# A change to a kernel

A Trainium2 kernel in raw Bass. Each change is traced through the code before it is run; then its result is given, and at the end why.

## The inputs

The reference program's inputs, by name, type and shape:

~~~text
x: float32 [1, 1024, 128]
ctx_1024: float32 [1, 6404, 128]
L0_attn_qkv_w: float32 [128, 384]
L0_attn_qkv_b: float32 [384]
L0_attn_proj_w: float32 [128, 128]
L0_attn_proj_b: float32 [128]
L0_ffn_gate_w: float32 [8, 128]
L0_ffn_w13_weight: float32 [8, 512, 128]
L0_ffn_w2_weight: float32 [8, 128, 256]
~~~

## The kernel

This version passes the check below. Parts that the changes do not touch are left out, as marked.

~~~python
import concourse.bass as bass
from concourse import mybir
from contextlib import ExitStack
P = 128
N = 1024
C = 128
H = 16
D = C // H
F = 6404
NE = 8
INTER = 256
TB = N // P
HALF = N // 2
HB = TB // 2
EPS = 1e-5
SCALE = float(D) ** -0.5
PARTS = 3
PAIRS = PARTS * D
MROW = PARTS * PAIRS
ONES = 0x3F803F80
GH = 4
NG = H // GH
VW = 32
KB = N // P
UNITS = 2 * NG
STEPS = UNITS * KB
UT = GH * HB
LEAD = 4
MAX_TILES = UNITS * UT
FB = F // P
FR = F - FB * P
CTX_CHUNKS = -(-(FB + 1) // 4)
CTX_EARLY = 5
ROWS_EARLY = 8
CTX_LOADS = 5
XJ = FB + 1
XA = 2 * XJ
NEWTON = 3
LAG = 4
WT_CHUNKS = NE + NE // 2
PROJ = (54, 9)
ACC = XJ + LAG
WT_FIRST, WT_EVERY = 14, 6
def max_tiles_at(n):
    first = UT + LEAD + 2 * n
    return range(min(first, MAX_TILES), min(first + 2, MAX_TILES))
def max_tile_of(t):
    u, i = divmod(t, UT)
    half, g = divmod(u, NG)
    return u, GH * g + i // HB, HB * half + i % HB
def context_chunk(c):
    blocks = range(4 * c, min(4 * c + 4, FB + 1))
    return blocks, 4 * c * P, min(4 * P, F - 4 * c * P)
def last_in_bank(bank):
    last = CTX_CHUNKS + GH * STEPS - 1
    return last - (last - bank) % 3
def row_chunk_at(k):
    c = ROWS_EARLY + k // 4
    return c if c < CTX_CHUNKS else None
def weight_chunk_at(k):
    w = (k - WT_FIRST) // WT_EVERY
    return w if k >= WT_FIRST and (k - WT_FIRST) % WT_EVERY == 0 and w < WT_CHUNKS else None
def build(nc, x, ctx, qkv_w, qkv_b, proj_w, proj_b, gate_w, w13, w2, out, kept_k, kept_q):
# ... lines 64 to 68 left out
    ALU = mybir.AluOpType
    ACT = mybir.ActivationFunctionType
    AX = mybir.AxisListType
    stack = ExitStack()
    with stack:
        def sb(name, shape, dt, scope=stack):
            return scope.enter_context(nc.sbuf_tensor(name, shape, dt))
        def sem(name):
            return stack.enter_context(nc.semaphore(name))
        ident = sb("ident", [P, P], f32)
        x_rows = sb("x_rows", [P, TB, C], f32)
        pre_norm = sb("pre_norm", [P, TB, C], f32)
        gate_T = sb("gate_T", [P, NE], f32)
        lt4 = sb("lt4", [P, 4, 4], f32)
        lt8 = sb("lt8", [P, NE, NE], f32)
        stats = sb("stats", [P, HB, 6], f32)
        mean_var = sb("mean_var", [P, HB, 2], f32)
        norm_s = sb("norm_s", [P, 4, HB], f32)
        whole = ExitStack()
        ctx_rows = sb("ctx_rows", [P, FB, C], f32, whole)
        ctx_rest = sb("ctx_rest", [FR, C], f32, whole)
        whole.close()
        ctx_lo = sb("ctx_lo", [P, FB, C], f32r)
        rest_lo = sb("rest_lo", [FR, C], f32r)
        ctx_T_hi = sb("ctx_T_hi", [P, F], f32r)
        ctx_T_lo = sb("ctx_T_lo", [P, F], f32r)
        early = ExitStack()
        stage = sb("stage", [P, 2, 512], f32, early)
        early.close()
        acc_T = sb("acc_T", [P, 2, HALF], f32)
        recip = sb("recip", [P, 2, HB * GH], f32)
        first = ExitStack()
        x1a_T_hi = sb("x1a_T_hi", [P, HALF], f32r, first)
        x1a_T_lo = sb("x1a_T_lo", [P, HALF], f32r, first)
        first.close()
        x2_T = sb("x2_T", [P, 2, HALF], f32)
        att = ExitStack()
        q_stack = sb("q_stack", [P, 2, H, HALF], bf16, att)
        k_stack = sb("k_stack", [P, H, N], bf16, att)
        v_strip = sb("v_strip", [P, KB, H, VW], f32, att)
        att_rows = sb("att_rows", [P, TB, C], f32, att)
# ... lines 110 to 148 left out
        combine = sb("combine", [P, TB, NE], f32, experts_only)
# ... lines 150 to 152 left out
        w13_rows_b = sb("w13_rows_b", [P, 2 * NE, C], f32, rows_a_end)
        rows_a_end.close()
        x2_T_hi = sb("x2_T_hi", [P, 2, HALF], f32r, rows_only)
        x2_T_lo = sb("x2_T_lo", [P, 2, HALF], f32r, rows_only)
        rows_only.close()
        w2_rows = sb("w2_rows", [P, NE, INTER], f32, experts_only)
        experts_only.close()
        x1_T_hi = (x1a_T_hi, x1b_T_hi)
        x1_T_lo = (x1a_T_lo, x1b_T_lo)
        psum = stack.enter_context(nc.psum_tensor("psum", [P, 8, 512], f32))
        def pair_of_banks(n):
            b = 2 * (n % 2)
            return psum[:, b:b + 2, :].rearrange("p b c -> p (b c)")
        def score_bank(n):
            return psum[:, 4 + n % 3, :]
        pv_bank = psum[:, 7, :]
        acc_banks = (psum[:, 7, :], psum[:, 3, :])
        weight_bank = psum[:, 1, :]
        gate_up_banks = (psum[:, 4:6, :], psum[:, 6:8, :])
        down_banks = (psum[:, 1, :], psum[:, 3, :])
        x_here = sem("x_here")
        wqkv_here = sem("wqkv_here")
        proj_here = sem("proj_here")
        ctx_here = [sem(f"ctx_here{n}") for n in range(CTX_LOADS)]
        ctx_rest_here = sem("ctx_rest_here")
        experts_here = [sem(f"experts_here{n}") for n in range(3)]
        ident_made = sem("ident_made")
        strips_set = sem("strips_set")
        masks_made = sem("masks_made")
        pre_bias = sem("pre_bias")
        stack_set = sem("stack_set")
        x_T_half = sem("x_T_half")
        k_made = sem("k_made")
        q_made = sem("q_made")
        k_kept = sem("k_kept")
        q_kept = [sem(f"q_kept{half}") for half in range(2)]
        stacked = [sem(f"stacked{n}") for n in range(3)]
        vec_ready = sem("vec_ready")
        vec_free = sem("vec_free")
        chain = sem("chain")
        pool_chain = sem("pool_chain")
        m_made = sem("m_made")
        m_rows = sem("m_rows")
        score_ready = sem("score_ready")
        score_done = sem("score_done")
        ctx_split = sem("ctx_split")
        pv_done = sem("pv_done")
        pv_taken = sem("pv_taken")
        o_read = sem("o_read")
        xa_ready = sem("xa_ready")
        xa_gelu = sem("xa_gelu")
        xa_hid = sem("xa_hid")
        xa_high = sem("xa_high")
        xa_low = (sem("xa_low_even"), sem("xa_low_odd"))
        xa_summed = sem("xa_summed")
        rows_high = sem("rows_high")
        rows_low = sem("rows_low")
        wt_ready = sem("wt_ready")
        wt_taken = sem("wt_taken")
        wt_split = sem("wt_split")
        acc_taken = sem("acc_taken")
        x2_split = sem("x2_split")
        shifted = sem("shifted")
        exp_ready = sem("exp_ready")
        gate_ready = sem("gate_ready")
        up_ready = sem("up_ready")
        moe_silu = sem("moe_silu")
        moe_act = sem("moe_act")
        down_ready = sem("down_ready")
        down_taken = sem("down_taken")
        normed = sem("normed")
        stored = sem("stored")
        block = stack.enter_context(nc.Block())
        @block.sync
        def _(sp):
            def stack_k(heads, n):
                sp.wait_ge(stack_set, 2 * n + 1)
                sp.wait_ge(k_kept, 16 * PARTS)
                src = kept_k.rearrange("j d h t -> (j d) h t")[:, heads, :].rearrange("r h t -> r (h t)")
                src = src.unsqueeze(0).broadcast_to([PARTS] + list(src.shape))
                sp.dma_start(k_stack[0:MROW, heads, :].rearrange("r h t -> r (h t)"), src).then_inc(stacked[n], 16)
            def stack_q(half, heads, n):
                sp.wait_ge(stack_set, 2 * n + 2 if n < 2 else 5)
                sp.wait_ge(q_kept[half], 16 * PARTS)
                for a in range(PARTS):
                    src = kept_q[half, a][:, heads, :].rearrange("d h t -> d (h t)")
                    src = src.unsqueeze(0).broadcast_to([PARTS] + list(src.shape))
                    sp.dma_start(q_stack[PAIRS * a:PAIRS * (a + 1), half, heads, :].rearrange("r h t -> r (h t)"),
                                 src).then_inc(stacked[n], 16)
# ... lines 242 to 289 left out
            sp.wait_ge(stored, 32)
        @block.gpsimd
        def _(pool):
            links = [0]
            def link(ins):
                links[0] += 1
                ins.then_inc(pool_chain, 1)
                pool.wait_ge(pool_chain, links[0])
            link(nc.gpsimd.memset(ident[:, :], 0.0))
            nc.gpsimd.affine_select(out=ident[:, :], in_=ident[:, :], compare_op=ALU.not_equal, fill=1.0, base=0,
                                    pattern=[[-1, P]], channel_multiplier=1).then_inc(ident_made, 1)
            pool.wait_ge(ident_made, 1)
            first, later = slice(0, GH), slice(GH, H)
            nc.gpsimd.memset(k_stack[64:P, first, :].bitcast(u32), ONES).then_inc(stack_set, 1)
            nc.gpsimd.memset(q_stack[64:P, 0, first, :].bitcast(u32), 0).then_inc(stack_set, 1)
            nc.gpsimd.memset(k_stack[64:P, later, :].bitcast(u32), ONES).then_inc(stack_set, 1)
            nc.gpsimd.memset(q_stack[64:P, 0, later, :].bitcast(u32), 0).then_inc(stack_set, 1)
            nc.gpsimd.memset(q_stack[64:P, 1, :, :].bitcast(u32), 0).then_inc(stack_set, 1)
            pool.wait_ge(stack_set, 5)
            for c in range(CTX_CHUNKS):
                _, col, width = context_chunk(c)
                pool.wait_ge(score_done, c + 1)
                nc.gpsimd.tensor_tensor(ctx_T_lo[:, col:col + width], stage[:, c % 2, 0:width],
                                        ctx_T_hi[:, col:col + width].bitcast(f32), ALU.subtract).then_inc(ctx_split, 1)
            pool.wait_ge(x_here, 16)
            pool.wait_ge(proj_here, 48)
            nc.gpsimd.tensor_tensor(pre_norm[:, :, :], x_rows[:, :, :],
                                    bias_p[:, :].unsqueeze(1).broadcast_to([P, TB, C]), ALU.add).then_inc(pre_bias, 1)
            for mask, n in ((lt4, 4), (lt8, NE)):
                link(nc.gpsimd.memset(mask[:, :, :], 1.0))
                nc.gpsimd.affine_select(out=mask[:, :, :], in_=mask[:, :, :], compare_op=ALU.is_ge, fill=0.0, base=-1,
                                        pattern=[[1, n], [-1, n]], channel_multiplier=0).then_inc(masks_made, 1)
            def high_rows(c):
                blocks, _, _ = context_chunk(c)
                whole = slice(blocks[0], min(blocks[-1] + 1, FB))
                nc.gpsimd.tensor_copy(ctx_hi[:, whole, :], ctx_rows[:, whole, :]).then_inc(rows_high, 1)
                pool.wait_ge(rows_high, c + 1)
            def low_rows(c):
                blocks, _, _ = context_chunk(c)
                whole = slice(blocks[0], min(blocks[-1] + 1, FB))
                low = nc.gpsimd.tensor_tensor(ctx_lo[:, whole, :], ctx_rows[:, whole, :],
                                              ctx_hi[:, whole, :].bitcast(f32), ALU.subtract)
                if blocks[-1] == FB:
                    link(low)
                    link(nc.gpsimd.tensor_copy(ctx_hi[0:FR, FB, :], ctx_rest[:, :]))
                    low = nc.gpsimd.tensor_tensor(rest_lo[:, :], ctx_rest[:, :],
                                                  ctx_hi[0:FR, FB, :].bitcast(f32), ALU.subtract)
                low.then_inc(rows_low, 1)
                pool.wait_ge(rows_low, c + 1)
            pool.wait_ge(score_ready, CTX_CHUNKS + GH * STEPS // 2)
            for c in range(ROWS_EARLY):
                high_rows(c)
                low_rows(c)
            pool.wait_ge(score_ready, CTX_CHUNKS + GH * STEPS)
            for k in range(XA):
                if k % 2 == 1:
                    rows = FR if k % XJ == FB else P
                    pool.wait_ge(xa_high, k + 1)
                    nc.gpsimd.tensor_tensor(hid_lo[0:rows, k % 4, :], hid[0:rows, k % 3, :],
                                            hid_hi[0:rows, k % 4, :].bitcast(f32), ALU.subtract).then_inc(xa_low[1], 1)
                    pool.wait_ge(xa_low[1], k // 2 + 1)
                c = row_chunk_at(k)
                if c is not None and k % 4 == 0:
# ... lines 353 to 355 left out
        @block.scalar
        def _(sc):
            sc.wait_ge(vec_ready, 1)
            nc.scalar.copy(x_T[:, HALF:N], pair_of_banks(0)[:, HALF:N]).then_inc(x_T_half, 1)
            sc.wait_ge(wqkv_here, 48)
            for n, (parts, made, w) in enumerate(((k_parts, k_made, 1), (q_parts, q_made, 0))):
                sc.wait_ge(vec_ready, n + 2)
                nc.scalar.activation(parts[:, 0, :], pair_of_banks(n + 1), ACT.Identity,
                                     bias=bias_col[:, w:w + 1]).then_inc(made, 1)
            for n, (parts, made, left) in enumerate(((k_parts, k_made, k_rest[:, :]), (q_parts, q_made, q_rest))):
                sc.wait_ge(vec_free, n + 2)
                nc.scalar.copy(parts[:, 1, :], left).then_inc(made, 1)
            def take_context(c):
                _, col, width = context_chunk(c)
                sc.wait_ge(score_ready, c + 1)
                nc.scalar.copy(ctx_T_hi[:, col:col + width], score_bank(c)[:, 0:width])
                if c >= 2:
                    sc.wait_ge(ctx_split, c - 1)
                nc.scalar.copy(stage[:, c % 2, 0:width], score_bank(c)[:, 0:width]).then_inc(score_done, 1)
            for c in range(CTX_CHUNKS):
                take_context(c)
            def take_pv(u):
                sc.wait_ge(pv_done, KB * (u + 1))
                if u >= 2:
                    sc.wait_ge(o_read, u - 1)
                nc.scalar.copy(o_T[:, u % 2, :], pv_bank).then_inc(pv_taken, 1)
            for n in range(STEPS):
                for hh in range(GH):
                    i = CTX_CHUNKS + GH * n + hh
                    sc.wait_ge(score_ready, i + 1)
                    if n >= 2 and hh == 0:
                        sc.wait_ge(pv_done, n - 1)
                    nc.scalar.activation(probs[:, n % 2, hh, :], score_bank(i), ACT.Exp, scale=SCALE).then_inc(score_done, 1)
                if n and n % KB == 0:
                    take_pv(n // KB - 1)
            def high(k):
                rows = FR if k % XJ == FB else P
                sc.wait_ge(xa_hid, k + 1)
                if k >= 4:
                    sc.wait_ge(xa_summed, k - 3)
                nc.scalar.copy(hid_hi[0:rows, k % 4, :], hid[0:rows, k % 3, :]).then_inc(xa_high, 1)
            def take_acc(th):
                sc.wait_ge(xa_summed, XJ * (th + 1))
                nc.scalar.copy(acc_T[:, th, :], acc_banks[th]).then_inc(acc_taken, 1)
            def router_exp(th):
                sc.wait_ge(shifted, th + 1)
                nc.scalar.activation(router[:, 1, :, :], router[:, 0, :, :], ACT.Exp).then_inc(exp_ready, 1)
            for k in range(XA):
                rows = FR if k % XJ == FB else P
                sc.wait_ge(xa_ready, k + 1)
                if k >= 2:
                    sc.wait_ge(xa_hid, k - 1)
                nc.scalar.activation(gelu[0:rows, k % 2, :], score_bank(k)[0:rows, :], ACT.Gelu_apprx_tanh).then_inc(xa_gelu, 1)
                if k == 1:
                    take_pv(UNITS - 1)
# ... lines 411 to 413 left out
                if w is not None:
                    sc.wait_ge(wt_ready, w + 1)
                    dst, at = (w13_T_hi, w) if w < NE else (w2_T, w - NE)
                    nc.scalar.copy(dst[:, 512 * at:512 * (at + 1)], weight_bank).then_inc(wt_taken, 1)
                if k == ACC:
                    take_acc(0)
# ... lines 420 to 423 left out
            for u in range(4 * NE):
                sc.wait_ge(gate_ready, u + 1)
                if u >= 3:
                    sc.wait_ge(moe_act, u - 2)
                nc.scalar.activation(silu[:, u % 3, :], gate_up_banks[u % 2][:, 0, :], ACT.Silu).then_inc(moe_silu, 1)
                if u == 11:
                    router_exp(1)
        @block.tensor
        def _(pe):
            mm = nc.tensor.matmul
            jobs = [0]
            def vec_slot():
                n = jobs[0]
                jobs[0] += 1
                if n >= 2:
                    pe.wait_ge(vec_free, n - 1)
                return pair_of_banks(n)
            def half_transposes(slot, src, th):
                for b in range(HB):
                    last = nc.tensor.transpose(slot[:, P * b:P * (b + 1)], src[:, HB * th + b, :], ident[:, :])
                last.then_inc(vec_ready, 1)
# ... lines 445 to 463 left out
            def context_transposes(c):
# ... lines 465 to 470 left out
                if c >= 3:
                    pe.wait_ge(score_done, c - 2)
                bank = score_bank(c)
                for n, j in enumerate(blocks):
# ... lines 475 to 479 left out
            def max_tile(t):
                _, h, tb = max_tile_of(t)
                half, b = divmod(tb, HB)
                slot = vec_slot()
                for n in range(2):
                    last = mm(slot[:, HALF * n:HALF * (n + 1)], q_stack[:, half, h, P * b:P * (b + 1)],
                              k_stack[:, h, HALF * n:HALF * (n + 1)], start=True, stop=True)
                last.then_inc(vec_ready, 1)
            def max_rows(u, behind=0):
                slot = vec_slot()
                pe.wait_ge(vec_free, jobs[0] - 1 - behind)
                nc.tensor.transpose(slot[0:UT, 0:P], neg_max[:, u, :], ident[:, :]).then_inc(vec_ready, 1)
            def attend_rows(u):
                slot = vec_slot()
                pe.wait_ge(pv_taken, u + 1)
                for b in range(HB):
                    last = nc.tensor.transpose(slot[:, P * b:P * (b + 1)], o_T[:, u % 2, P * b:P * (b + 1)], ident[:, :])
                last.then_inc(vec_ready, 1)
            def scores(n, hh):
                u, kb = divmod(n, KB)
                half, g = divmod(u, NG)
                i = CTX_CHUNKS + GH * n + hh
                h = GH * g + hh
                pe.wait_ge(score_done, i - 2)
                mm(score_bank(i), k_stack[:, h, P * kb:P * (kb + 1)], q_stack[:, half, h, :],
                   start=True, stop=True).then_inc(score_ready, 1)
            def weighted_sums(n):
                u, kb = divmod(n, KB)
                g = u % NG
                if kb == 0 and n:
                    pe.wait_ge(pv_taken, u)
                pe.wait_ge(score_done, CTX_CHUNKS + GH * (n + 1))
                for hh in range(GH):
                    last = mm(pv_bank[VW * hh:VW * (hh + 1), :], v_strip[:, kb, GH * g + hh, :], probs[:, n % 2, hh, :],
                              start=(kb == 0), stop=(kb == KB - 1))
                last.then_inc(pv_done, 1)
            def attended_T(th):
                slot = vec_slot()
                pe.wait_ge(vec_free, jobs[0] - 1)
                half_transposes(slot, att_rows, th)
            def project(th):
                slot = vec_slot()
                pe.wait_ge(vec_free, jobs[0] - 1)
                pe.wait_ge(proj_here, 48)
                for b in range(HB):
                    last = mm(slot[:, C * b:C * (b + 1)], att_T[:, P * b:P * (b + 1)], wproj[:, :], start=True, stop=True)
                last.then_inc(vec_ready, 1)
            def rows_to_T(th, norms):
                slot = vec_slot()
                pe.wait_ge(normed, norms)
                half_transposes(slot, x_rows, th)
# ... lines 531 to 567 left out
            def cross(k):
# ... lines 569 to 574 left out
                else:
                    pe.wait_ge(score_done, last_in_bank(k % 3) + 1)
                bank = score_bank(k)[0:rows, :]
                cs = slice(P * j, P * j + rows)
                mm(bank, ctx_T_hi[:, cs], x1_T_hi[th][:, :], start=True, stop=False)
                mm(bank, ctx_T_hi[:, cs], x1_T_lo[th][:, :], start=False, stop=False)
                mm(bank, ctx_T_lo[:, cs], x1_T_hi[th][:, :], start=False, stop=True).then_inc(xa_ready, 1)
            def cross_sum(k):
                th, j = divmod(k, XJ)
                rows = FR if j == FB else P
                if k < XJ and j % 4 == 0:
                    pe.wait_ge(rows_low, j // 4 + 1)
                pe.wait_ge(xa_low[k % 2], k // 2 + 1)
                hi = ctx_hi[0:rows, j, :]
                lo = rest_lo[:, :] if j == FB else ctx_lo[:, j, :]
                mm(acc_banks[th], hi, hid_hi[0:rows, k % 4, :], start=(j == 0), stop=False)
                mm(acc_banks[th], lo, hid_hi[0:rows, k % 4, :], start=False, stop=False)
                mm(acc_banks[th], hi, hid_lo[0:rows, k % 4, :], start=False, stop=(j == FB)).then_inc(xa_summed, 1)
            def weight_transposes(w):
                if w % 4 == 0:
# ... lines 595 to 605 left out
            def crossed_rows(th):
                slot = vec_slot()
                pe.wait_ge(acc_taken, th + 1)
                for b in range(HB):
                    last = nc.tensor.transpose(slot[:, P * b:P * (b + 1)], acc_T[:, th, P * b:P * (b + 1)], ident[:, :])
                last.then_inc(vec_ready, 1)
            def router_logits(th):
                slot = vec_slot()
                pe.wait_ge(x2_split, th + 1)
                for b in range(HB):
                    last = mm(slot[:, NE * b:NE * (b + 1)], x2_T[:, th, P * b:P * (b + 1)], gate_T[:, :], start=True, stop=True)
                last.then_inc(vec_ready, 1)
            pe.wait_ge(ctx_split, CTX_CHUNKS)
            for k in range(XA + LAG):
                if k < XA:
                    cross(k)
                if k == 0:
                    weighted_sums(STEPS - 1)
                if k == PROJ[1] - 3:
                    attend_rows(UNITS - 1)
                if k == LAG:
                    pe.wait_ge(pv_taken, UNITS)
                if k == PROJ[1]:
                    attended_T(1)
                if k == PROJ[1] + 3:
                    project(1)
                if k == PROJ[1] + 12:
                    rows_to_T(1, 2)
                    x1_jobs.append(jobs[0])
                w = weight_chunk_at(k)
                if w is not None:
                    weight_transposes(w)
                if k == ACC + 3:
                    crossed_rows(0)
                if k == ACC + 12:
                    rows_to_T(0, 3)
                if k == ACC + 15:
                    router_logits(0)
                if k >= LAG:
                    cross_sum(k - LAG)
            def gate_up(u):
                m, ib = divmod(u, 2)
                th, e = divmod(m, NE)
                for n, (ready, read) in enumerate(((gate_ready, moe_silu), (up_ready, moe_act))):
                    if u >= 2:
                        pe.wait_ge(read, u - 1)
                    col = 2 * INTER * e + INTER * n + P * ib
                    hi, lo = w13_T_hi[:, col:col + P], w13_T_lo[:, col:col + P]
                    bank = gate_up_banks[u % 2][:, n, :]
                    mm(bank, hi, x2_T_hi[:, th, :], start=True, stop=False)
                    mm(bank, hi, x2_T_lo[:, th, :], start=False, stop=False)
                    mm(bank, lo, x2_T_hi[:, th, :], start=False, stop=True).then_inc(ready, 1)
            def down(m):
                e = m % NE
                pe.wait_ge(moe_act, 2 * m + 2)
                if m == 1:
                    pe.wait_ge(acc_taken, 2)
                if m >= 2:
                    pe.wait_ge(down_taken, m - 1)
                for b in range(HB):
                    for ib in range(2):
                        last = mm(down_banks[m % 2][:, C * b:C * (b + 1)], act[:, 2 * (m % 2) + ib, P * b:P * (b + 1)],
                                  w2_T[:, (2 * e + ib) * C:(2 * e + ib + 1) * C], start=(ib == 0), stop=(ib == 1))
                last.then_inc(down_ready, 1)
            pe.wait_ge(wt_split, NE)
            pe.wait_ge(wt_taken, WT_CHUNKS)
            for m in range(2 * NE):
                if m == NE:
                    pe.wait_ge(x2_split, 2)
                gate_up(2 * m)
                gate_up(2 * m + 1)
                if m == 0:
                    crossed_rows(1)
                if m:
                    down(m - 1)
                if m == 3:
# ... lines 682 to 686 left out
        def _(ve):
            V = nc.vector
            links, jobs = [0], [0]
            def link(ins):
                links[0] += 1
                ins.then_inc(chain, 1)
                ve.wait_ge(chain, links[0])
            def vec_slot():
                n = jobs[0]
                jobs[0] += 1
                ve.wait_ge(vec_ready, n + 1)
                return pair_of_banks(n)
            link(V.memset(v_strip[:, :, :, :], 0.0))
            V.memset(v_strip[:, :, :, D:D + 1], 1.0).then_inc(strips_set, 1)
            slot = vec_slot()
            V.tensor_copy(x_T[:, 0:HALF], slot[:, 0:HALF]).then_inc(vec_free, 1)
            ve.wait_ge(wqkv_here, 48)
            for parts, made, left, w in ((k_parts, k_made, k_rest[:, :], 1), (q_parts, q_made, q_rest, 0)):
                slot = vec_slot()
                ve.wait_ge(made, 1)
                V.scalar_tensor_tensor(out=left, in0=slot, scalar=bias_col[:, w:w + 1], in1=parts[:, 0, :],
                                       op0=ALU.add, op1=ALU.subtract).then_inc(vec_free, 1)
            for parts, made, left in ((k_parts, k_made, k_rest[:, :]), (q_parts, q_made, q_rest)):
                ve.wait_ge(made, 2)
                V.tensor_tensor(parts[:, 2, :], left, parts[:, 1, :], ALU.subtract).then_inc(made, 1)
            slot = vec_slot()
            ve.wait_ge(strips_set, 1)
            for kb in range(KB):
                last = V.tensor_tensor(v_strip[:, kb, :, 0:D], slot[:, C * kb:C * (kb + 1)].rearrange("p (h d) -> p h d", d=D),
                                       bias_v[:, :].rearrange("p (h d) -> p h d", d=D), ALU.add)
            last.then_inc(vec_free, 1)
            def row_max(t):
                slot = vec_slot()
                u, i = divmod(t, UT)
                V.tensor_reduce(neg_max[:, u, i:i + 1], slot, axis=AX.X, op=ALU.max, negate=True).then_inc(vec_free, 1)
            def split_max(u):
                slot = vec_slot()
                src = slot[0:UT, 0:P]
                if u >= 2:
                    ve.wait_ge(m_rows, 16 * PARTS * (u - 1))
                link(V.tensor_copy(m_parts[:, u % 2, 0, :], src))
                V.tensor_tensor(m_rest[:, u % 2, :], src, m_parts[:, u % 2, 0, :], ALU.subtract).then_inc(vec_free, 1)
                ve.wait_ge(vec_free, jobs[0])
                link(V.tensor_copy(m_parts[:, u % 2, 1, :], m_rest[:, u % 2, :]))
                V.tensor_tensor(m_parts[:, u % 2, 2, :], m_rest[:, u % 2, :], m_parts[:, u % 2, 1, :],
                                ALU.subtract).then_inc(m_made, 1)
            def divide(u):
                half, g = divmod(u, NG)
                slot = vec_slot()
                sums = slot[:, 0:HALF].rearrange("p (s w) -> p s w", w=VW)
                V.reciprocal(recip[:, u % 2, :].unsqueeze(2), sums[:, :, D:D + 1]).then_inc(o_read, 1)
                ve.wait_ge(o_read, u + 1)
                dst = att_rows[:, HB * half:HB * (half + 1), GH * D * g:GH * D * (g + 1)]
                over = recip[:, u % 2, :].rearrange("p (b h) -> p b h", h=GH).unsqueeze(3).broadcast_to([P, HB, GH, D])
                V.tensor_tensor(dst.rearrange("p b (h d) -> p b h d", d=D), sums[:, :, 0:D].rearrange("p (b h) d -> p b h d", h=GH),
                                over, ALU.mult).then_inc(vec_free, 1)
            def flat(rows, th):
                return rows[:, HB * th:HB * (th + 1), :].rearrange("p t c -> p (t c)")
            def norm_stats(th):
                for b in range(HB):
                    last = V.bn_stats(stats[:, b, :], pre_norm[:, HB * th + b, :])
                link(last)
                for b in range(HB):
                    last = V.bn_aggr(mean_var[:, b, :], stats[:, b, :])
                link(last)
            def norm_start():
                var, r = norm_s[:, 0, :], norm_s[:, 1, :]
                link(V.tensor_scalar(var, mean_var[:, :, 1], EPS, None, ALU.add))
                link(V.tensor_scalar(r.bitcast(i32), var.bitcast(i32), -0.5, float(0x5F3759DF), ALU.mult, ALU.add))
            def norm_newton():
                var, r, t, t2 = (norm_s[:, i, :] for i in range(4))
                link(V.scalar_tensor_tensor(out=t, in0=r, scalar=-0.5, in1=r, op0=ALU.mult, op1=ALU.mult))
                link(V.tensor_tensor(t2, t, var, ALU.mult))
                link(V.scalar_tensor_tensor(out=r, in0=t2, scalar=1.5, in1=r, op0=ALU.add, op1=ALU.mult))
            def norm_root():
                norm_start()
                for _ in range(NEWTON):
                    norm_newton()
            def norm_apply(th):
                for b in range(HB):
                    tb = HB * th + b
                    last = V.tensor_scalar(x_rows[:, tb, :], pre_norm[:, tb, :], mean_var[:, b, 0:1], norm_s[:, 1, b:b + 1],
                                           ALU.subtract, ALU.mult)
                last.then_inc(normed, 1)
            def take_attended():
                slot = vec_slot()
                V.tensor_copy(att_T[:, :], slot[:, 0:HALF]).then_inc(vec_free, 1)
            def add_projected(th):
                slot = vec_slot()
                ve.wait_ge(pre_bias, 1)
                V.tensor_tensor(flat(pre_norm, th), slot[:, 0:HALF], flat(pre_norm, th), ALU.add).then_inc(vec_free, 1)
                ve.wait_ge(vec_free, jobs[0])
            def split_x1(th):
                slot = vec_slot()
                link(V.tensor_copy(x1_T_hi[th][:, :], slot[:, 0:HALF]))
                V.tensor_tensor(x1_T_lo[th][:, :], slot[:, 0:HALF], x1_T_hi[th][:, :].bitcast(f32), ALU.subtract).then_inc(vec_free, 1)
            for t in range(UT):
                row_max(t)
            split_max(0)
            for t in range(UT, UT + LEAD):
                row_max(t)
            for n in range(STEPS):
                u, kb = divmod(n, KB)
                if kb == 2 and u:
                    divide(u - 1)
                if n == PROJ[0]:
                    take_attended()
                if n == PROJ[0] + 1:
                    add_projected(0)
                    norm_stats(0)
                if n == PROJ[0] + 3:
                    norm_root()
                if n == PROJ[0] + 4:
                    norm_apply(0)
                if n == PROJ[0] + 6:
                    split_x1(0)
                if kb == KB - 2 and u + 1 < UNITS:
                    split_max(u + 1)
                for t in max_tiles_at(n):
                    row_max(t)
            def add_crossed(th):
                slot = vec_slot()
                V.tensor_tensor(flat(pre_norm, th), slot[:, 0:HALF], flat(x_rows, th), ALU.add).then_inc(vec_free, 1)
                ve.wait_ge(vec_free, jobs[0])
            def split_x2(th):
                slot = vec_slot()
                V.tensor_copy(x2_T[:, th, :], slot[:, 0:HALF]).then_inc(vec_free, 1)
                ve.wait_ge(vec_free, jobs[0])
                link(V.tensor_copy(x2_T_hi[:, th, :], x2_T[:, th, :]))
                V.tensor_tensor(x2_T_lo[:, th, :], x2_T[:, th, :], x2_T_hi[:, th, :].bitcast(f32), ALU.subtract).then_inc(x2_split, 1)
            def over_e(a):
                return a.unsqueeze(2).broadcast_to([P, HB, NE])
            sh, ex, sc, masked, sel, wt = (router[:, i, :, :] for i in range(6))
            groups, rank4, rank8 = router[:, 6, :, 0:4], router[:, 6, :, 4:8], router[:, 7, :, :]
            def route_shift():
                slot = vec_slot()
                V.tensor_copy(logits[:, :, :], slot[:, 0:HB * NE].rearrange("p (t e) -> p t e", e=NE)).then_inc(vec_free, 1)
                ve.wait_ge(vec_free, jobs[0])
                link(V.tensor_reduce(small[:, 0, :], logits[:, :, :], axis=AX.X, op=ALU.max))
                V.tensor_tensor(sh, logits[:, :, :], over_e(small[:, 0, :]), ALU.subtract).then_inc(shifted, 1)
            def beats(val, n):
                vi = val.unsqueeze(2).broadcast_to([P, HB, n, n])
                vj = val.unsqueeze(3).broadcast_to([P, HB, n, n])
                V.tensor_tensor(pairs(0, n), vi, vj, ALU.is_gt)
                link(V.tensor_tensor(pairs(1, n), vi, vj, ALU.is_ge))
            def ties(lt, n):
                link(V.tensor_tensor(pairs(1, n), pairs(1, n), lt.unsqueeze(1).broadcast_to([P, HB, n, n]), ALU.mult))
                link(V.tensor_tensor(pairs(0, n), pairs(0, n), pairs(1, n), ALU.max))
            def rank(dst, n):
                link(V.tensor_reduce(dst, pairs(0, n), axis=AX.X, op=ALU.add))
            def pairs(i, n):
                return pair[:, i, 0:HB * n * n].rearrange("p (t j i) -> p t j i", j=n, i=n)
            def route_softmax(th):
                ve.wait_ge(exp_ready, th + 1)
                link(V.tensor_reduce(small[:, 1, :], ex, axis=AX.X, op=ALU.add))
                link(V.reciprocal(small[:, 2, :], small[:, 1, :]))
                link(V.tensor_tensor(sc, ex, over_e(small[:, 2, :]), ALU.mult))
            def route_groups():
                link(V.tensor_tensor(groups, sc[:, :, 0::2], sc[:, :, 1::2], ALU.max))
                ve.wait_ge(masks_made, 2)
                beats(groups, 4)
                ties(lt4[:, :, :], 4)
                rank(rank4, 4)
            def mask_groups():
                link(V.tensor_scalar(groups, rank4, 2.0, None, ALU.is_lt))
                link(V.tensor_tensor(masked.rearrange("p t (g o) -> p t g o", o=2), sc.rearrange("p t (g o) -> p t g o", o=2),
                                     groups.unsqueeze(3).broadcast_to([P, HB, 4, 2]), ALU.mult))
            def route_experts(th):
                link(V.tensor_scalar(sel, rank8, 2.0, None, ALU.is_lt))
                link(V.tensor_tensor(wt, masked, sel, ALU.mult))
                link(V.tensor_reduce(small[:, 3, :], wt, axis=AX.X, op=ALU.add))
                link(V.reciprocal(small[:, 0, :], small[:, 3, :]))
                link(V.tensor_tensor(combine[:, HB * th:HB * (th + 1), :], wt, over_e(small[:, 0, :]), ALU.mult))
            def low(k):
                rows = FR if k % XJ == FB else P
                ve.wait_ge(xa_high, k + 1)
                V.tensor_tensor(hid_lo[0:rows, k % 4, :], hid[0:rows, k % 3, :], hid_hi[0:rows, k % 4, :].bitcast(f32),
                                ALU.subtract).then_inc(xa_low[0], 1)
            def low_weights(e):
                cols = slice(2 * INTER * e, 2 * INTER * (e + 1))
                ve.wait_ge(wt_taken, e + 1)
                V.tensor_tensor(w13_T_lo[:, cols], weight_bank, w13_T_hi[:, cols].bitcast(f32), ALU.subtract).then_inc(wt_split, 1)
            for k in range(XA):
                rows = FR if k % XJ == FB else P
                ve.wait_ge(xa_gelu, k + 1)
                if k >= 3:
                    ve.wait_ge(xa_low[(k - 3) % 2], (k - 3) // 2 + 1)
                V.tensor_tensor(hid[0:rows, k % 3, :], gelu[0:rows, k % 2, :], score_bank(k)[0:rows, :], ALU.mult).then_inc(xa_hid, 1)
                if k % 2 == 1:
                    low(k - 1)
                w = weight_chunk_at(k - 1)
                if w is not None and w < NE:
                    low_weights(w)
                if k == PROJ[1] - 3:
                    divide(UNITS - 1)
                if k == PROJ[1]:
                    take_attended()
                if k == PROJ[1] + 3:
                    add_projected(1)
                if k == PROJ[1] + 4:
                    norm_stats(1)
                if k == PROJ[1] + 5:
                    norm_start()
                if k in range(PROJ[1] + 6, PROJ[1] + 6 + NEWTON):
                    norm_newton()
                if k == PROJ[1] + 9:
                    norm_apply(1)
                if k == PROJ[1] + 12:
                    split_x1(1)
                if k == ACC + 3:
                    add_crossed(0)
                if k == ACC + 4:
                    norm_stats(0)
                if k == ACC + 5:
                    norm_start()
                if k in range(ACC + 6, ACC + 6 + NEWTON):
                    norm_newton()
                if k == ACC + 9:
                    norm_apply(0)
                if k == ACC + 12:
                    split_x2(0)
                if k == ACC + 15:
                    route_shift()
                if k == ACC + 20:
                    route_softmax(0)
                if k == ACC + 22:
                    route_groups()
                if k == ACC + 24:
                    mask_groups()
                if k == ACC + 26:
                    beats(masked, NE)
                if k == ACC + 28:
                    ties(lt8[:, :, :], NE)
                if k == ACC + 30:
                    rank(rank8, NE)
                if k == ACC + 31:
                    route_experts(0)
            def hidden(u):
                m, ib = divmod(u, 2)
                ve.wait_ge(moe_silu, u + 1)
                ve.wait_ge(up_ready, u + 1)
                if m >= 2:
                    ve.wait_ge(down_ready, m - 1)
                V.tensor_tensor(act[:, 2 * (m % 2) + ib, :], silu[:, u % 3, :], gate_up_banks[u % 2][:, 1, :],
                                ALU.mult).then_inc(moe_act, 1)
            def add_expert(m):
                th, e = divmod(m, NE)
                ve.wait_ge(down_ready, m + 1)
                if e:
                    ve.wait_ge(down_taken, m)
                for b in range(HB):
                    tb = HB * th + b
                    base = pre_norm if e else x_rows
                    last = V.scalar_tensor_tensor(out=pre_norm[:, tb, :], in0=down_banks[m % 2][:, C * b:C * (b + 1)],
                                                  scalar=combine[:, tb, e:e + 1], in1=base[:, tb, :], op0=ALU.mult, op1=ALU.add)
                last.then_inc(down_taken, 1)
            for m in range(2 * NE):
                hidden(2 * m)
                hidden(2 * m + 1)
                if m == 0:
                    add_crossed(1)
                    norm_stats(1)
                if m:
                    add_expert(m - 1)
                if m == 1:
                    norm_root()
                if m == 2:
                    norm_apply(1)
                if m == 3:
                    split_x2(1)
                if m == 4:
                    route_shift()
                if m == 6:
                    route_softmax(1)
                    route_groups()
                    mask_groups()
                if m == 7:
                    beats(masked, NE)
                    ties(lt8[:, :, :], NE)
                    rank(rank8, NE)
                    route_experts(1)
                if m == NE + 1:
                    ve.wait_ge(down_taken, NE)
                    norm_stats(0)
                if m == NE + 2:
                    norm_root()
                if m == NE + 3:
                    norm_apply(0)
            add_expert(2 * NE - 1)
            ve.wait_ge(down_taken, 2 * NE)
            norm_stats(1)
            norm_root()
            norm_apply(1)
_INS = ['x', 'ctx_1024', 'L0_attn_qkv_w', 'L0_attn_qkv_b', 'L0_attn_proj_w', 'L0_attn_proj_b', 'L0_ffn_gate_w',
        'L0_ffn_w13_weight', 'L0_ffn_w2_weight']
def kernel(**inputs):
    import numpy as _np
    import concourse.bacc as _bacc
    from concourse import mybir as _mybir
    from concourse.bass_utils import run_bass_kernel_spmd as _run
    nc = _bacc.Bacc("TRN2", target_bir_lowering=False, num_devices=1)
    arrays, args = {}, []
    for name in _INS:
        a = _np.ascontiguousarray(inputs[name])
        arrays[f"in_{name}"] = a
        args.append(nc.dram_tensor(f"in_{name}", a.shape, _mybir.dt.from_np(a.dtype), kind="ExternalInput").ap())
    args.append(nc.dram_tensor("out_0", (1, N, C), _mybir.dt.float32, kind="ExternalOutput").ap())
    args.append(nc.dram_tensor("kept_k", (PARTS, D, H, N), _mybir.dt.bfloat16, kind="Internal").ap())
    args.append(nc.dram_tensor("kept_q", (2, PARTS, D, H, HALF), _mybir.dt.bfloat16, kind="Internal").ap())
# ... lines 996 to 999 left out
~~~

## The check

Each version is built for the chip and then run in the instruction-level simulator with its race detector on. The run must end, and the outputs must be finite and agree with the reference within bounds. A version can fail by a data race, a semaphore race, a deadlock, NaN or inf, wrong values, a read of memory that it has not written, or a refusal by the build. The simulator fills memory that was never written with NaN and refuses most reads of bytes that still belong to an earlier tile.

## Change 1, to the kernel above

~~~diff
--- before.py
+++ after.py
@@ -91,10 +91,10 @@
         ctx_lo = sb("ctx_lo", [P, FB, C], f32r)
         rest_lo = sb("rest_lo", [FR, C], f32r)
         ctx_T_hi = sb("ctx_T_hi", [P, F], f32r)
+        unsplit = ExitStack()
+        ctx_T = sb("ctx_T", [P, F], f32, unsplit)
+        unsplit.close()
         ctx_T_lo = sb("ctx_T_lo", [P, F], f32r)
-        early = ExitStack()
-        stage = sb("stage", [P, 2, 512], f32, early)
-        early.close()
         acc_T = sb("acc_T", [P, 2, HALF], f32)
         recip = sb("recip", [P, 2, HB * GH], f32)
         first = ExitStack()
@@ -170,6 +170,7 @@
         weight_bank = psum[:, 1, :]
         gate_up_banks = (psum[:, 4:6, :], psum[:, 6:8, :])
         down_banks = (psum[:, 1, :], psum[:, 3, :])
+        last_banks = [psum[:, 4 + b, 0:C] for b in range(HB)]
         x_here = sem("x_here")
         wqkv_here = sem("wqkv_here")
         proj_here = sem("proj_here")
@@ -195,6 +196,7 @@
         m_rows = sem("m_rows")
         score_ready = sem("score_ready")
         score_done = sem("score_done")
+        ctx_high = sem("ctx_high")
         ctx_split = sem("ctx_split")
         pv_done = sem("pv_done")
         pv_taken = sem("pv_taken")
@@ -219,7 +221,9 @@
         moe_silu = sem("moe_silu")
         moe_act = sem("moe_act")
         down_ready = sem("down_ready")
+        down_block = sem("down_block")
         down_taken = sem("down_taken")
+        last_sum = sem("last_sum")
         normed = sem("normed")
         stored = sem("stored")
         block = stack.enter_context(nc.Block())
@@ -308,9 +312,12 @@
             pool.wait_ge(stack_set, 5)
             for c in range(CTX_CHUNKS):
                 _, col, width = context_chunk(c)
+                cols = slice(col, col + width)
                 pool.wait_ge(score_done, c + 1)
-                nc.gpsimd.tensor_tensor(ctx_T_lo[:, col:col + width], stage[:, c % 2, 0:width],
-                                        ctx_T_hi[:, col:col + width].bitcast(f32), ALU.subtract).then_inc(ctx_split, 1)
+                nc.gpsimd.tensor_copy(ctx_T_hi[:, cols], ctx_T[:, cols]).then_inc(ctx_high, 1)
+                pool.wait_ge(ctx_high, c + 1)
+                nc.gpsimd.tensor_tensor(ctx_T_lo[:, cols], ctx_T[:, cols], ctx_T_hi[:, cols].bitcast(f32),
+                                        ALU.subtract).then_inc(ctx_split, 1)
             pool.wait_ge(x_here, 16)
             pool.wait_ge(proj_here, 48)
             nc.gpsimd.tensor_tensor(pre_norm[:, :, :], x_rows[:, :, :],
@@ -365,15 +372,10 @@
             for n, (parts, made, left) in enumerate(((k_parts, k_made, k_rest[:, :]), (q_parts, q_made, q_rest))):
                 sc.wait_ge(vec_free, n + 2)
                 nc.scalar.copy(parts[:, 1, :], left).then_inc(made, 1)
-            def take_context(c):
+            for c in range(CTX_CHUNKS):
                 _, col, width = context_chunk(c)
                 sc.wait_ge(score_ready, c + 1)
-                nc.scalar.copy(ctx_T_hi[:, col:col + width], score_bank(c)[:, 0:width])
-                if c >= 2:
-                    sc.wait_ge(ctx_split, c - 1)
-                nc.scalar.copy(stage[:, c % 2, 0:width], score_bank(c)[:, 0:width]).then_inc(score_done, 1)
-            for c in range(CTX_CHUNKS):
-                take_context(c)
+                nc.scalar.copy(ctx_T[:, col:col + width], score_bank(c)[:, 0:width]).then_inc(score_done, 1)
             def take_pv(u):
                 sc.wait_ge(pv_done, KB * (u + 1))
                 if u >= 2:
@@ -639,7 +641,7 @@
                     crossed_rows(0)
                 if k == ACC + 12:
                     rows_to_T(0, 3)
-                if k == ACC + 15:
+                if k == ACC + 17:
                     router_logits(0)
                 if k >= LAG:
                     cross_sum(k - LAG)
@@ -663,10 +665,14 @@
                 if m >= 2:
                     pe.wait_ge(down_taken, m - 1)
                 for b in range(HB):
+                    rows = last_banks[b] if m == 2 * NE - 1 else down_banks[m % 2][:, C * b:C * (b + 1)]
                     for ib in range(2):
-                        last = mm(down_banks[m % 2][:, C * b:C * (b + 1)], act[:, 2 * (m % 2) + ib, P * b:P * (b + 1)],
+                        last = mm(rows, act[:, 2 * (m % 2) + ib, P * b:P * (b + 1)],
                                   w2_T[:, (2 * e + ib) * C:(2 * e + ib + 1) * C], start=(ib == 0), stop=(ib == 1))
-                last.then_inc(down_ready, 1)
+                    if m == 2 * NE - 1:
+                        last.then_inc(down_block, 1)
+                if m < 2 * NE - 1:
+                    last.then_inc(down_ready, 1)
             pe.wait_ge(wt_split, NE)
             pe.wait_ge(wt_taken, WT_CHUNKS)
             for m in range(2 * NE):
@@ -776,9 +782,11 @@
                 ve.wait_ge(pre_bias, 1)
                 V.tensor_tensor(flat(pre_norm, th), slot[:, 0:HALF], flat(pre_norm, th), ALU.add).then_inc(vec_free, 1)
                 ve.wait_ge(vec_free, jobs[0])
-            def split_x1(th):
+            def high_x1(th):
                 slot = vec_slot()
                 link(V.tensor_copy(x1_T_hi[th][:, :], slot[:, 0:HALF]))
+                return slot
+            def low_x1(th, slot):
                 V.tensor_tensor(x1_T_lo[th][:, :], slot[:, 0:HALF], x1_T_hi[th][:, :].bitcast(f32), ALU.subtract).then_inc(vec_free, 1)
             for t in range(UT):
                 row_max(t)
@@ -799,7 +807,7 @@
                 if n == PROJ[0] + 4:
                     norm_apply(0)
                 if n == PROJ[0] + 6:
-                    split_x1(0)
+                    low_x1(0, high_x1(0))
                 if kb == KB - 2 and u + 1 < UNITS:
                     split_max(u + 1)
                 for t in max_tiles_at(n):
@@ -808,11 +816,13 @@
                 slot = vec_slot()
                 V.tensor_tensor(flat(pre_norm, th), slot[:, 0:HALF], flat(x_rows, th), ALU.add).then_inc(vec_free, 1)
                 ve.wait_ge(vec_free, jobs[0])
-            def split_x2(th):
+            def take_x2(th):
                 slot = vec_slot()
                 V.tensor_copy(x2_T[:, th, :], slot[:, 0:HALF]).then_inc(vec_free, 1)
                 ve.wait_ge(vec_free, jobs[0])
+            def high_x2(th):
                 link(V.tensor_copy(x2_T_hi[:, th, :], x2_T[:, th, :]))
+            def low_x2(th):
                 V.tensor_tensor(x2_T_lo[:, th, :], x2_T[:, th, :], x2_T_hi[:, th, :].bitcast(f32), ALU.subtract).then_inc(x2_split, 1)
             def over_e(a):
                 return a.unsqueeze(2).broadcast_to([P, HB, NE])
@@ -892,7 +902,9 @@
                 if k == PROJ[1] + 9:
                     norm_apply(1)
                 if k == PROJ[1] + 12:
-                    split_x1(1)
+                    slot = high_x1(1)
+                if k == PROJ[1] + 13:
+                    low_x1(1, slot)
                 if k == ACC + 3:
                     add_crossed(0)
                 if k == ACC + 4:
@@ -904,8 +916,12 @@
                 if k == ACC + 9:
                     norm_apply(0)
                 if k == ACC + 12:
-                    split_x2(0)
-                if k == ACC + 15:
+                    take_x2(0)
+                if k == ACC + 13:
+                    high_x2(0)
+                if k == ACC + 14:
+                    low_x2(0)
+                if k == ACC + 17:
                     route_shift()
                 if k == ACC + 20:
                     route_softmax(0)
@@ -953,7 +969,9 @@
                 if m == 2:
                     norm_apply(1)
                 if m == 3:
-                    split_x2(1)
+                    take_x2(1)
+                    high_x2(1)
+                    low_x2(1)
                 if m == 4:
                     route_shift()
                 if m == 6:
@@ -972,9 +990,19 @@
                     norm_root()
                 if m == NE + 3:
                     norm_apply(0)
-            add_expert(2 * NE - 1)
-            ve.wait_ge(down_taken, 2 * NE)
-            norm_stats(1)
+            ve.wait_ge(down_taken, 2 * NE - 1)
+            for b in range(HB):
+                tb = HB + b
+                ve.wait_ge(down_block, b + 1)
+                V.scalar_tensor_tensor(out=pre_norm[:, tb, :], in0=last_banks[b],
+                                       scalar=combine[:, tb, NE - 1:NE], in1=pre_norm[:, tb, :], op0=ALU.mult,
+                                       op1=ALU.add).then_inc(last_sum, 1)
+                ve.wait_ge(last_sum, b + 1)
+                last = V.bn_stats(stats[:, b, :], pre_norm[:, tb, :])
+            link(last)
+            for b in range(HB):
+                last = V.bn_aggr(mean_var[:, b, :], stats[:, b, :])
+            link(last)
             norm_root()
             norm_apply(1)
 _INS = ['x', 'ctx_1024', 'L0_attn_qkv_w', 'L0_attn_qkv_b', 'L0_attn_proj_w', 'L0_attn_proj_b', 'L0_ffn_gate_w',
~~~

### Trace

1. Hunks in order.
 - SBUF: `stage` goes. `ctx_T` [P, F] f32 is opened in `unsplit` and closed at once, just before `ctx_T_lo`.
 - PSUM: `last_banks` names columns 0:128 of banks 4 to 7.
 - Semaphores added: `ctx_high`, `down_block`, `last_sum`.
 - GpSimd: the context loop makes `ctx_T_hi` by `tensor_copy`, then subtracts into `ctx_T_lo`.
 - ScalarE: one copy per chunk into `ctx_T`; the `ctx_split` wait is gone.
 - TensorE: `router_logits(0)` moves from ACC+15 to ACC+17; `down(15)` writes four banks with `down_block`.
 - VectorE: `split_x1` and `split_x2` are cut into pieces on different k; `route_shift` moves to ACC+17; the last expert is added and measured block by block.

2. Space and aliasing. `ctx_T` takes 6404·4 = 25616 bytes and is released, so `ctx_T_lo`, the same size, begins at the same address. The same construction puts `ctx_lo` on `ctx_rows`. `stage` was released before `acc_T`, so its removal moves no later tensor. No address changes and no space grows. The question left is whether sharing `ctx_T` with `ctx_T_lo` is safe.

3. Context chunks, first trip. CTX_CHUNKS = ceil(51/4) = 13. For c=0 ScalarE waits `score_ready` 1, writes `ctx_T[:, 0:512]` and raises `score_done` to 1. GpSimd waits `score_done` 1, copies into `ctx_T_hi[:, 0:512]` and waits `ctx_high` 1. It then subtracts in place over columns 0:512.
 The out and in0 patterns coincide element for element, both 4 bytes wide, so no element is overwritten before its own read. The Trainium skill warns that successive Pool instructions do not order the Q7 cores; `pool.wait_ge(ctx_high, c + 1)` covers the dependence of the subtraction on the copy, and partitions match anyway.
 At c=12 the columns are 6144:6404, width 260, inside F. ScalarE running ahead writes only later columns, so it never touches a chunk that GpSimd is changing.

4. Removed waits. The old `sc.wait_ge(ctx_split, c - 1)` protected the two-slot `stage`. Each chunk now has its own columns, so there is no slot to reuse. Does TensorE still see `ctx_T_hi`, now written by GpSimd? `pe.wait_ge(ctx_split, CTX_CHUNKS)` needs 13, and each increment follows a wait on that chunk's `ctx_high`. Both halves are complete before `cross(0)`.
 The score bank is released by `score_done`, attached to the only remaining copy out of it. That still gives one increment per chunk, so later counts such as CTX_CHUNKS + GH·(n+1) hold.

5. Operand legality. Both GpSimd instructions have only SBUF operands. The high part is written through an f32r tensor, as is the low part; the bitcast to f32 is used only for reading. ScalarE reads PSUM and writes f32 to SBUF. Nothing here breaks an engine rule.

6. `split_x1`. For th=0, `low_x1(0, high_x1(0))` issues the same two instructions as before. For th=1, XJ=51: the high part runs at k=21 and the low at k=22, with `slot` kept in the outer function. No assignment to that name lies between, since helpers have local ones.
 Can TensorE overwrite the slot? Its next job is `crossed_rows(0)` at k = ACC+3 = 58, which takes the other pair; the same pair is protected by `pe.wait_ge(vec_free, n - 1)`. The single `vec_free` increment now comes with the low part at k=22, and no VectorE job intervenes, so `jobs[0]` still matches at `add_crossed`. `link` orders the high part before its read.

7. `split_x2` and the router. ACC=55: take at k=67, high at 68, low at 69, router jobs at 72. `take_x2` waits for its copy through `vec_free`; `high_x2` is linked; `low_x2` raises `x2_split` to 1. TensorE at k=72 waits for that, and VectorE needs only crossings through k=69 to produce it.
 Both engines keep the order crossed, rows, logits, so slot numbers agree. The slot uses bank 0 or 2, away from `weight_bank` 1 and accumulator bank 3. On VectorE, `route_shift` at 72 waits for logits issued on TensorE after `cross(72)` and before `cross_sum(68)`.

8. Can the later `shifted` close a cycle with ScalarE? `router_exp(0)` waits `shifted` 1, which comes at VectorE k=72 after `xa_gelu` 73. A call at k ≤ 71 would stop ScalarE before gelu 72; at k=72 or later, up to the softmax at 75, gelu 72 has already been issued. The call site is in the left-out lines, which the change does not touch, so no fault can be asserted from it. The printed part has room for it before `route_softmax(0)`, but this remains open.

9. The last `down`, m=15. It waits `moe_act` 32 and `down_taken` 14. `moe_act` 32 means `hidden(31)` is done, so banks 5 and 7 have been read. Each `hidden(u)` waits `moe_silu` u+1, so ScalarE's reads of banks 4 and 6 are finished too. Block b writes bank 4+b with start at ib=0 and stop at ib=1, one group per bank. `down_block` rises on the ib=1 matmul, and VectorE reads bank 4+b after `down_block` b+1 while TensorE may be in bank 5+b or later. That pairing never shares a bank.

10. Counts. `down_ready` now reaches 15. Its largest printed uses are `hidden` with m=15, needing 14, and `add_expert(14)`, needing 15. `add_expert(14)` brings `down_taken` to 15, matched by `ve.wait_ge(down_taken, 2 * NE - 1)`. The call of `down(15)` itself is in a left-out range; the old code needed it for `add_expert(15)`.

11. Final arithmetic. For b=0..3, tb=4..7 and the scalar is `combine[:, tb, 7:8]`, matching th=1, e=7. `in1` is `pre_norm` after expert 14, complete by the `down_taken` wait. One input is PSUM, one SBUF, and the scalar is [P, 1].
 `last_sum` b+1 is waited on before `bn_stats` reads that block, a wait that same-engine read-after-write needs. Linking the final `bn_stats` before aggregation, linking the final `bn_aggr`, then root and apply repeat `norm_stats(1)`. Old reads of `mean_var` by `norm_apply(0)` at m=11 lie behind many later waits. `normed` gains the same single increment for the store.

12. Later write of `x2_T_hi`. It reuses bytes of weight rows, and its write moves from k=67 to 68, while the w13 chunks end at k = 14+6·7 = 56. A later write cannot weaken that order.

13. Weighing. No certain fault appears. The riskiest new access is the in-place subtraction over `ctx_T`; `pool.wait_ge(score_done, c + 1)`, the `ctx_high` wait and TensorE's `ctx_split` wait close it. The remaining risk is a deadlock through the unseen place of `router_exp(0)`. The forecast is that the version will pass.

Verdict before the run: it passes the check (chance of passing: 87 in 100).

### Result

The version passed the check.

## Why change 1 passed

A near version failed with a data race:

~~~text
PsumBankConflict: PSUM bank conflict (core 0): DVE READ(psum) and the earlier PE WRITE(psum) both use PSUM bank 3, partitions 0-31, and nothing orders them: the earlier instruction is PE instruction #1907 and engine DVE is only synchronized with PE instructions through #1901.
Prior Instruction I-4602 :  PE Matmult out=[dt.float32@psum_set+1920:[[4096, 128], [1, 128]]] in=[dt.float32@w2_T_set+1920:[[2048, 128], [1, 128]], dt.float32@act_set+1920:[[2048, 128], [1, 128]]] start_tensor_calc=False stop_tensor_calc=True tile_size=(128, 128) tile_position=(0, 0)  update:S[down_block]++1
[cut]
~~~

From that version to this one:

~~~diff
--- before.py
+++ after.py
@@ -171,4 +171,5 @@
         gate_up_banks = (psum[:, 4:6, :], psum[:, 6:8, :])
         down_banks = (psum[:, 1, :], psum[:, 3, :])
+        last_banks = [psum[:, 4 + b, 0:C] for b in range(HB)]
         x_here = sem("x_here")
         wqkv_here = sem("wqkv_here")
@@ -665,6 +666,7 @@
                     pe.wait_ge(down_taken, m - 1)
                 for b in range(HB):
+                    rows = last_banks[b] if m == 2 * NE - 1 else down_banks[m % 2][:, C * b:C * (b + 1)]
                     for ib in range(2):
-                        last = mm(down_banks[m % 2][:, C * b:C * (b + 1)], act[:, 2 * (m % 2) + ib, P * b:P * (b + 1)],
+                        last = mm(rows, act[:, 2 * (m % 2) + ib, P * b:P * (b + 1)],
                                   w2_T[:, (2 * e + ib) * C:(2 * e + ib + 1) * C], start=(ib == 0), stop=(ib == 1))
                     if m == 2 * NE - 1:
@@ -993,5 +995,5 @@
                 tb = HB + b
                 ve.wait_ge(down_block, b + 1)
-                V.scalar_tensor_tensor(out=pre_norm[:, tb, :], in0=down_banks[1][:, C * b:C * (b + 1)],
+                V.scalar_tensor_tensor(out=pre_norm[:, tb, :], in0=last_banks[b],
                                        scalar=combine[:, tb, NE - 1:NE], in1=pre_norm[:, tb, :], op0=ALU.mult,
                                        op1=ALU.add).then_inc(last_sum, 1)
~~~

The easiest place to break was the last expert. `last.then_inc(down_block, 1)` follows each block's second matmul, so VectorE starts on block b while TensorE may still be writing later blocks.

In the near version all four blocks went to `down_banks[1]`, bank 3. The earlier write starts at 1920 = 3·512 + 384, so it is block 3's columns; it is PE #1907, while DVE was ordered only through #1901. If those eight matmuls are numbered consecutively, #1901 ends block 0, so the read was likely block 0's. Disjoint columns did not help.

The line that keeps this version right is `last_banks = [psum[:, 4 + b, 0:C] for b in range(HB)]`. Block b has bank 4+b to itself, and `ve.wait_ge(down_block, b + 1)` covers the last expert's only matmuls in it. The earlier users of banks 4 to 7 are finished by `pe.wait_ge(moe_act, 2 * m + 2)`, which is 32 at m=15.

The message states the rule for the bank and partitions 0-31. The Trainium skill's PSUM page agrees: two engines must not touch one bank × quadrant at once, whatever the address. The unchanged experts are safe in one bank because `down_ready` rises only after all four blocks.

On a chip. No chip run of this version is shown, and a pass in the simulator leaves that open.

The trace in hindsight. The forecast was right. Step 9 decided it: it gave each block its own bank, showed the earlier readers of banks 4 to 7 finished, and saw that VectorE and TensorE are in different banks. Step 3 closed the in-place subtraction correctly.

Recounted: 13 chunks, last width 260, 25616 bytes, ACC = 55, `moe_act` 32, `down_taken` 14 and then 15.

Step 8 rested on the left-out call of `router_exp(0)`; the pass settles that no deadlock arises there in the simulator. Step 10 took the call of `down(15)` from a left-out range. Step 12's claim that `x2_T_hi` "reuses bytes of weight rows" rests partly on left-out allocations.

To carry over. When a completion signal is split so that a reader starts on one block while TensorE still writes the next, check that the blocks lie in different PSUM banks or quadrants, not only in different columns, and that each new bank's earlier readers are waited for.
